# A change to a kernel

A Trainium2 kernel in raw Bass. Each change is traced through the code before it is run; then its result is given, and at the end why.

## The inputs

From the reference program:

~~~python
kernel_name = 'mk_flamingo_gated_d2_seqx_r8_f4b7b9'
~~~

The reference program's inputs, by name, type and shape:

~~~text
x: float32 [8, 256, 128]
ctx_768: float32 [8, 512, 96]
g_xattn: float32 [2]
g_ffn: float32 [2]
L0_xattn_Wq: float32 [128, 1024]
L0_xattn_Wk: float32 [96, 1024]
L0_xattn_Wv: float32 [96, 1024]
L0_xattn_Wo: float32 [1024, 128]
L0_xattn_bo: float32 [128]
L0_xattn_q_down: float32 [128, 32]
L0_xattn_q_up: float32 [32, 1024]
L0_xattn_q_alpha: float32 [1]
L0_xattn_k_down: float32 [96, 32]
L0_xattn_k_up: float32 [32, 1024]
L0_xattn_k_alpha: float32 [1]
L0_xattn_v_down: float32 [96, 32]
L0_xattn_v_up: float32 [32, 1024]
L0_xattn_v_alpha: float32 [1]
L0_xattn_o_down: float32 [1024, 32]
L0_xattn_o_up: float32 [32, 128]
L0_xattn_o_alpha: float32 [1]
L0_xattn_Wk_ipa: float32 [96, 1024]
L0_xattn_Wv_ipa: float32 [96, 1024]
L0_ffn_W1: float32 [8, 512, 128]
L0_ffn_W2: float32 [8, 128, 512]
L0_ffn_Wr: float32 [8, 128]
L1_xattn_Wq: float32 [128, 128]
L1_xattn_bq: float32 [128]
L1_xattn_Wk: float32 [96, 128]
L1_xattn_bk: float32 [128]
L1_xattn_Wv: float32 [96, 128]
L1_xattn_bv: float32 [128]
L1_xattn_Wo: float32 [128, 128]
L1_xattn_bo: float32 [128]
L1_ffn_ew: float32 [6, 3]
L1_ffn_act_w: float32 [6]
L1_ffn_We: float32 [20, 128, 128]
L1_ffn_be: float32 [20, 128]
L1_ffn_Wq: float32 [6, 128, 128]
L1_ffn_Wk: float32 [6, 128, 128]
L1_ffn_Wv: float32 [6, 128, 128]
L1_ffn_Wo: float32 [6, 128, 128]
L1_ffn_ln_g: float32 [128]
L1_ffn_ln_b: float32 [128]
~~~

## The kernel

This version passes the check below. Parts that the changes do not touch are left out, as marked.

~~~python
from contextlib import ExitStack
import numpy as np
import concourse.bass as bass
from concourse import mybir
ALU = mybir.AluOpType
ACT = mybir.ActivationFunctionType
AX = mybir.AxisListType
F32 = mybir.dt.float32
F32R = mybir.dt.float32r
U32 = mybir.dt.uint32
B, N, D, S, CD = 8, 256, 128, 512, 96
TT = N // 128
IPA = 4
SM = S - IPA
# ... lines 15 to 17 left out
H1, DH1 = 8, 16
KT = S // 128
SCALE0, SCALE1 = DH0 ** -0.5, DH1 ** -0.5
RANK = 32
E, DFF = 8, 512
NODES, MAX_PREV = 6, 5
GH = 4
LNS = 4
EPS_LN, EPS_OUT = 1e-5, 1e-6
C_GX, C_GF, C_QA, C_KA, C_VA, C_OA = 0, 2, 4, 5, 6, 7
C_EW, C_AW = 8, 26
# ... lines 29 to 40 left out
    return out
def at(turn, per_turn, k):
    return k if turn is None else turn * per_turn + k
# ... lines 44 to 62 stand in the diff
    ctx = ExitStack()
    with ctx:
        def sb(name, shape, dt=F32, stack=ctx):
            return stack.enter_context(nc.sbuf_tensor(name, shape, dt))
        def sem(name):
            return ctx.enter_context(nc.semaphore(name))
        def dram(name, shape):
            return nc.dram_tensor(name, shape, F32, kind="Internal").ap()
        ps = ctx.enter_context(nc.psum_tensor("ps", [128, 8, 512], F32))
# ... lines 72 to 78 stand in the diff
        x3T_all = sb("x3T_all", [128, B, N])
# ... lines 80 to 86 stand in the diff
        mv = sb("mv", [128, TT, 2])
        st6 = sb("st6", [128, TT, 6])
        rstd = sb("rstd", [128, TT])
        var_e = sb("var_e", [128, TT])
        w_in = sem("w_in")
        apart_tally = sem("apart_tally")
# ... lines 93 to 98 left out
        pool_chain = sem("pool_chain")
# ... lines 100 to 154 left out
        x3T_psum = sem("x3T_psum")
        x3T_done = sem("x3T_done")
        loop_a_done = sem("loop_a_done")
# ... lines 158 to 172 stand in the diff
        wv = sb("wv", [96, ID0], stack=sa)
        wo = sb("wo", [128, PAIRS, D], stack=sa)
        w1T = sb("w1T", [128, E * DFF], stack=sa)
        w2T = sb("w2T", [128, E * DFF // 128, D], stack=sa)
        xw = sb("xw", [128, 4, D], stack=sa)
# ... lines 178 to 180 left out
        probs = sb("probs", [128, 2, KT * N], stack=sa)
# ... lines 182 to 222 left out
        vblk = x3T_all[:, 2:4, :].rearrange("p a b -> p (a b)").rearrange("p (j s c) -> p j s c", s=2, j=PAIRS)
        wqT = x3T_all[:, 4:8, :].rearrange("p a b -> p (a b)").rearrange("p (j c) -> p j c", j=PAIRS)
# ... lines 225 to 227 left out
        kst = k12[0:64, 1, :, :]
        def place_b():
            sa.close()
# ... lines 231 to 258 stand in the diff
        CH_DVE_A = 44
        block = ctx.enter_context(nc.Block())
        N_W, N_MOE, N_B = 22, 2, 8 * NODES
        @block.sync
        def _(sp):
            for dst, src in (
                (cst[:], T["cst"]), (x_all[:, :, :], T["x"].rearrange("b (t p) d -> p (b t) d", p=128)),
# ... lines 266 to 273 left out
            ):
                sp.dma_start(dst, src).then_inc(w_in, 16)
            def load_ctx(b):
                src = T["ctxT"][bass.ds(b, 1)].rearrange("a c s -> (a c) s")
                sp.dma_start(ctxT[:], src).then_inc(ctx_in, 16)
# ... lines 279 to 289 left out
            def bounce(i, last):
                sp.wait_ge(x_lo, at(i, 2, 2))
                sp.dma_start(qx_dram, qx12[:, :, :].bitcast(F32)).then_inc(x_parts_out, 16)
                sp.dma_start(kx_dram, kx12[:, :, :].bitcast(F32)).then_inc(x_parts_out, 16)
                sp.wait_ge(x_parts_out, at(i, 32, 32))
                for s in range(2):
                    for r in range(2):
                        sp.dma_start(qst[32 * s + 16 * r:32 * s + 16 * r + 16].bitcast(F32),
                                     qx_dram[:, s].rearrange("(h d) q -> d h q", h=H1)).then_inc(x_stacks_in, 16)
                        sp.dma_start(kst[32 * r + 16 * s:32 * r + 16 * s + 16].bitcast(F32),
                                     kx_dram[:, s].rearrange("(h d) q -> d h q", h=H1)).then_inc(x_stacks_in, 16)
            with sp.Fori(0, B - 1) as i:
                bounce(i, False)
                sp.wait_ge(ctx_used, at(i, 1, 1))
                load_ctx(i + 1)
            bounce(B - 1, True)
            sp.wait_ge(loop_a_done, 3)
            raw = TB["raw"]
            for c, ((eq, ek, ev), _src) in enumerate(EDGES):
# ... lines 309 to 333 stand in the diff
            g.memset(mxs[:, :, :].bitcast(F32), 0.0)
            g.memset(vpx[:, :, :, :], 0.0)
            g.memset(ones[:], 1.0)
            g.memset(sumsel[:, :, :], 0.0)
            g.memset(pow_c[:], -0.5)
            g.memset(sel4f[:, :, :], 0.0)
            g.memset(sel8f[:, :, :], 0.0)
            g.iota(topi[:, 0, :], [[1, E]], base=0, channel_multiplier=0).then_inc(pool_const, 1)
            pool.wait_ge(pool_const, 1)
            g.tensor_copy(iota8[:], topi[:, 0, :])
            g.memset(sumsel[:, 0, 0:16], 1.0)
            g.memset(sumsel[:, 1, 16:32], 1.0)
            for base in (0, 32, 64, 96):
                last = g.affine_select(out=sel4f[:, :, :], in_=sel4f[:, :, :], compare_op=ALU.not_equal, fill=1.0,
# ... lines 348 to 377 stand in the diff
            pe.wait_ge(w_in, 16 * N_W)
            pe.wait_ge(pool_const, 2)
            for h in range(2):
# ... lines 381 to 412 left out
            def l0(i):
# ... lines 414 to 420 left out
                for n in range(20):
                    bank = 2 + n % 4
# ... lines 423 to 438 left out
                def row_max(h):
                    p0 = 64 * (h % 2)
                    if h >= 1:
                        pe.wait_ge(max_done, at(i, H0, h))
                    if h % GH == 0 and h:
                        pe.wait_ge(nmT_ready, at(i, H0 // GH, h // GH))
                    for t in range(TT):
                        last = mm(ps[:, t, 0:SM], q12[p0:p0 + 64, 0, h // 2, 128 * t:128 * t + 128],
                                  k12[p0:p0 + 64, 0, h // 2, 0:SM], start=True, stop=True)
                    last.then_inc(max_full, 1)
                def maxima_T(gr):
                    pe.wait_ge(nm_parts, at(i, H0 // GH, gr + 1))
                    for t in range(TT):
                        last = pe.transpose(ps[:, 0, 128 * t:128 * t + 128], mxs[:, t, :].bitcast(F32), ident[:])
                    last.then_inc(nmT_psum, 1)
                def scores(h):
                    p0 = 64 * (h % 2)
                    if h % GH == 0:
                        pe.wait_ge(nmT_ready, at(i, H0 // GH, h // GH + 1))
                    if h >= 2:
                        pe.wait_ge(probs_ready, at(i, H0, h - 1))
                    elif h == 0:
                        pe.wait_ge(hi_done, at(i, 20, 20))
                    for k in range(KT):
                        o = ps[:, 2 + 2 * (h % 2) + k // 2, N * (k % 2):N * (k % 2) + N]
                        for n, (a, b) in enumerate(((0, 0), (0, 1), (1, 0))):
                            mm(o, k12[p0:p0 + 64, a, h // 2, 128 * k:128 * k + 128], q12[p0:p0 + 64, b, h // 2, :],
                               start=(n == 0), stop=False)
                        last = mm(o, sel4[p0:p0 + 64, h % GH, :], nmT[p0:p0 + 64, :], start=False, stop=True)
                    last.then_inc(score_full, 1)
# ... lines 469 to 542 left out
            def cross(i):
# ... lines 544 to 565 left out
                def scores(n):
                    h = ORDER8[n]
                    if n >= 2:
                        pe.wait_ge(x_probs_ready, at(i, H1, n - 1))
                    elif n == 0:
                        pe.wait_ge(x_v, at(i, 1, 1))
                    for k in range(KT):
                        o = ps[:, 2 + 2 * (n % 2) + k // 2, N * (k % 2):N * (k % 2) + N]
                        mm(o, kst[:, h, 128 * k:128 * k + 128], qst[:, h, :], start=True, stop=False)
                        last = mm(o, sel8[:, h, :], nmT[0:64, :], start=False, stop=True)
                    last.then_inc(x_score_full, 1)
                def values(n):
                    h = ORDER8[n]
                    c0 = 32 * (h // 2)
                    pe.wait_ge(x_probs_ready, at(i, H1, n + 1))
                    for k in range(KT):
                        pr = probs[:, n % 2, N * k:N * k + N]
                        mm(ps[c0:c0 + 32, 6, 0:N], vpx[:, k, h, :], pr, start=(n < 4 and k == 0),
                           stop=(n >= 4 and k == KT - 1), skip_group_check=True, tile_position=(0, c0))
                        last = mm(ps[c0:c0 + 32, 6, N:2 * N], sumsel[:, h % 2, :], pr, start=False,
                                  stop=(n >= 4 and k == KT - 1), skip_group_check=True, tile_position=(0, c0))
                    last.then_inc(x_pv, 1)
# ... lines 588 to 604 left out
            pe.wait_ge(x3T_done, B + 1)
            mm(ps[:, 5, 0:128], ident[:], ident[:], start=True, stop=True).then_inc(loop_a_done, 1)
            raw, fw, fb = TB["raw"], TB["fw"], TB["fb"]
            pe.wait_ge(w_b_in, 16 * N_B)
            for c in range(NODES):
                if c >= 4:
                    pe.wait_ge(fb_done, c - 3)
                b = c % 4
                for n in range(3):
                    mm(ps[:, b, 128 * n:128 * n + 128], raw[:, c, n, :], raw[:, c, 4 + n, :], start=True, stop=True)
                for n in range(3):
                    last = mm(ps[:, b, 384 + n:385 + n], raw[:, c, 4 + n, :], cst[:, C_BE + EDGES[c][0][n]:C_BE + EDGES[c][0][n] + 1],
                              start=True, stop=True)
                last.then_inc(fb_psum, 1)
            pe.wait_ge(fb_done, NODES)
            for c in range(NODES):
                last = mm(ps[:, 5, c:c + 1], raw[:, c, 7, :], fb[:, c, 2:3], start=True, stop=True)
# ... lines 622 to 704 stand in the diff
            act.wait_ge(w_in, 16 * N_W)
            a.activation(tanh_g[:], cst[:, C_GX:C_GX + 4], ACT.Tanh).then_inc(gates_tanh, 1)
            act.sem_inc(x3T_done, 1)
            def l0(i):
                act.wait_ge(xnT_psum, at(i, 3, 1))
                a.copy(xnT[:], ps[:, 6, 0:N]).then_inc(xnT_ready, 1)
                for n in range(20):
                    act.wait_ge(fill_full, at(i, 20, n + 1))
                    src = ps[:, 2 + n % 4, :]
                    if n < 4:
                        dst = q12[:, 0, 2 * n:2 * n + 2, :].rearrange("p a b -> p (a b)")
                    elif n < 12:
                        dst = k12[:, 0, n - 4, :]
                    else:
                        k, h = divmod(n - 12, 2)
                        dst = v0[:, k, 512 * h:512 * h + 512]
                    a.copy(dst, src).then_inc(hi_done, 1)
                    if n == 5:
                        act.wait_ge(ipa_shifted, at(i, 1, 1))
                        a.activation(pi[:, :, :], pi[:, :, :], ACT.Exp, scale=SCALE0).then_inc(ipa_exp, 1)
                def maxima(gr):
                    act.wait_ge(nmT_psum, at(i, H0 // GH, gr + 1))
                    if gr:
                        act.wait_ge(score_full, at(i, H0, GH * gr))
                    a.copy(nmT[:], ps[:, 0, 0:N]).then_inc(nmT_ready, 1)
# ... lines 730 to 753 left out
            def cross(i):
# ... lines 755 to 766 left out
                a.copy(nmT[:], ps[:, 0, 0:N]).then_inc(x_nmT_ready, 1)
                for n in range(H1):
                    act.wait_ge(x_score_full, at(i, H1, n + 1))
                    if n >= 2:
                        act.wait_ge(x_pv, at(i, H1, n - 1))
                    b = 2 + 2 * (n % 2)
                    a.activation(probs[:, n % 2, :], ps[:, b:b + 2, :].rearrange("p a b -> p (a b)"),
                                 ACT.Exp, scale=SCALE1).then_inc(x_probs_ready, 1)
                act.wait_ge(x3T_psum, at(i, 1, 1))
                a.copy(x3T_all[:, bass.ds(i, 1), :], ps[:, 6, 0:N]).then_inc(x3T_done, 1)
            with act.Fori(0, B) as i:
# ... lines 778 to 780 left out
            act.wait_ge(x3T_done, B + 1)
            a.copy(tanh_g[:, 0:1], tanh_g[:, 0:1]).then_inc(loop_a_done, 1)
# ... lines 783 to 814 stand in the diff
            chain = [0]
            def link(turn, per_turn, base, ins):
                chain[0] += 1
                ins.then_inc(dve_chain, 1)
                dve.wait_ge(dve_chain, at(turn, per_turn, base + chain[0]))
            def plink(ins):
                link(None, 0, 0, ins)
# ... lines 822 to 832 left out
            v.tensor_scalar(tmp128[:], ones[:], cst[:, C_BV:C_BV + 1], None, ALU.mult).then_inc(dve_const, 1)
# ... lines 834 to 867 left out
            def layernorm(i, l, src):
                for t in range(TT):
                    ins = v.bn_stats(st6[:, t, :], src(t))
                lnk(i, ins, apart=True)
                for t in range(TT):
                    ins = v.bn_aggr(mv[:, t, :], st6[:, t, :])
                ins.then_inc(ln_var, 1)
                dve.wait_ge(ln_rstd, at(i, LNS, l + 1))
                for t in range(TT):
                    ins = v.tensor_scalar(xn[:, t, :], src(t), mv[:, t, 0:1], rstd[:, t:t + 1], ALU.subtract, ALU.mult)
                ins.then_inc(xn_ready, 1)
            def l0(i):
# ... lines 880 to 888 left out
                for n in range(12):
# ... lines 890 to 895 left out
                    src = ps[:, 2 + n % 4, :]
# ... lines 897 to 901 left out
                def row_max(h):
                    dve.wait_ge(max_full, at(i, H0, h + 1))
                    ins = v.tensor_reduce(nm[:, :, h:h + 1], ps[:, 0:2, 0:SM], AX.X, ALU.max, negate=True)
                    ins.then_inc(max_done, 1)
                    if h % GH == GH - 1:
                        gr = h // GH
                        dve.wait_ge(max_done, at(i, H0, h + 1))
                        if gr:
                            dve.wait_ge(nmT_psum, at(i, H0 // GH, gr))
                        src = nm[:, :, GH * gr:GH * gr + GH]
                        hi = mxs[:, :, :].rearrange("p t (a b) -> p t a b", a=2)[:, :, :, 0:GH]
                        lo = mxs[:, :, :].rearrange("p t (a b) -> p t a b", a=2)[:, :, :, 32:32 + GH]
                        srcb = src.unsqueeze(2).broadcast_to((128, TT, 2, GH))
                        lnk(i, v.tensor_copy(hi, srcb))
                        v.tensor_tensor(lo, srcb, hi.bitcast(F32), ALU.subtract).then_inc(nm_parts, 1)
# ... lines 917 to 935 left out
            def moe(i):
# ... lines 937 to 943 left out
                for t in range(TT):
                    ins = v.max_index(topi[:, t, :], top[:, t, :], lg[:, t, :])
                lnk(i, ins)
                lnk(i, v.tensor_copy(topf[:, :, :], topi[:, :, :]))
                for t in range(TT):
                    v.tensor_scalar(gate[:, t, :], iota8[:], topf[:, t, 0:1], None, ALU.is_equal)
                    ins = v.tensor_scalar(gate2[:, t, :], iota8[:], topf[:, t, 1:2], None, ALU.is_equal)
# ... lines 951 to 955 left out
                for t in range(TT):
                    ins = v.tensor_scalar(gate[:, t, :], gate[:, t, :], gw[:, 4, t:t + 1], None, ALU.mult)
                lnk(i, ins)
                for t in range(TT):
                    ins = v.scalar_tensor_tensor(gate[:, t, :], gate2[:, t, :], gw[:, 5, t:t + 1], gate[:, t, :], ALU.mult, ALU.add)
                lnk(i, ins)
                def experts(g):
                    dve.wait_ge(w2_done, at(i, 16, 8 * g + 8))
                    for e in range(4 * g, 4 * g + 4):
                        for t in range(TT):
                            y = ps[:, 4 + 2 * g + t, 128 * (e % 4):128 * (e % 4) + 128]
                            ins = v.scalar_tensor_tensor(xs[:, t, :], y, gate[:, t, e:e + 1], xs[:, t, :], ALU.mult, ALU.add)
# ... lines 968 to 977 left out
            def cross(i):
# ... lines 979 to 985 left out
                for h in range(H1):
                    dve.wait_ge(x_max_full, at(i, H1, h + 1))
                    ins = v.tensor_reduce(nm[:, :, h:h + 1], ps[:, 0:2, :], AX.X, ALU.max, negate=True).then_inc(x_max_done, 1)
# ... lines 989 to 1011 left out
            dve.wait_ge(x3_ready, B)
            v.memset(nm[:, 0, 0:1], 0.0).then_inc(loop_a_done, 1)
            raw, fw, fb = TB["raw"], TB["fw"], TB["fb"]
            dve.wait_ge(w_b_in, 16 * N_B)
            for c in range(NODES):
# ... lines 1017 to 1022 left out
                v.tensor_scalar(fw[:, c, 3, :], raw[:, c, 3, :], ew(0), None, ALU.mult)
                v.tensor_scalar(fb[:, c, 3:4], cst[:, C_BE + EDGES[c][0][0]:C_BE + EDGES[c][0][0] + 1], ew(0), None, ALU.mult)
                v.tensor_scalar(fw[:, c, 4, :], raw[:, c, 7, :], aw, None, ALU.mult).then_inc(fb_done, 1)
            dve.wait_ge(fb_psum, NODES + 1)
            for c in range(NODES):
                ins = v.tensor_scalar(fb[:, c, 4:5], ps[:, 5, c:c + 1], cst[:, C_AW + c:C_AW + c + 1], None, ALU.mult)
            ins.then_inc(fb_done, 1)
# ... lines 1030 to 1036 stand in the diff
                if apart:
# ... lines 1038 to 1092 stand in the diff
    I = {k: np.asarray(v) for k, v in inputs.items()}
    tr = lambda a: np.ascontiguousarray(np.swapaxes(a, -1, -2))
    row = lambda a: np.broadcast_to(a.reshape(1, -1), (128, a.size))
# ... lines 1096 to 1124 left out
    for name, a in arrays.items():
        a = np.ascontiguousarray(a)
        feed[f"in_{name}"] = a
        T[name] = nc.dram_tensor(f"in_{name}", a.shape, mybir.dt.from_np(a.dtype), kind="ExternalInput").ap()
# ... lines 1129 to 1132 left out
~~~

## The check

Each version is built for the chip and then run in the instruction-level simulator with its race detector on. The run must end, and the outputs must be finite and agree with the reference within bounds. A version can fail by a data race, a semaphore race, a deadlock, NaN or inf, wrong values, a read of memory that it has not written, or a refusal by the build. The simulator fills memory that was never written with NaN and refuses most reads of bytes that still belong to an earlier tile.

## Change 1, to the kernel above

~~~diff
--- before.py
+++ after.py
@@ -44,19 +44,9 @@
 def wait_apart(eng, tally, sem, value):
     eng.wait_ge(sem, value)
     eng.sem_inc(tally, 1)
-def node_schedule():
-    out = [("proj", 0, 0), ("proj", 1, 0), ("max", 0, 0)]
-    for c in range(NODES):
-        out += [("attend", 0, c), ("max", 1, c), ("node", 0, c)]
-        if c + 1 < NODES:
-            out += [("proj", 0, c + 1)]
-        out += [("attend", 1, c)]
-        if c + 1 < NODES:
-            out += [("max", 0, c + 1)]
-        out += [("node", 1, c)]
-        if c + 1 < NODES:
-            out += [("proj", 1, c + 1)]
-    return out
+ROWS = 4
+STEPS = ROWS * NODES
+TURNS_B = B // ROWS
 ORDER8 = (0, 2, 4, 6, 1, 3, 5, 7)
 def build(nc, T, out):
     EDGES = edges()
@@ -72,7 +62,7 @@
         vw_dram = dram("vw_dram", (B, H0 * IPA, D))
         qx_dram = dram("qx_dram", (128, 2, N))
         kx_dram = dram("kx_dram", (128, 2, S))
-        qk_dram = [dram(f"qk_dram{r}", (128, 2, 2, N)) for r in range(2)]
+        qk_dram = [dram(f"qk_dram{r}", (128, 2, 2, N)) for r in range(ROWS)]
         cst = sb("cst", [128, C_ALL])
         ident = sb("ident", [128, 128])
         x_all = sb("x_all", [128, B * TT, D])
@@ -80,7 +70,7 @@
         tanh_g = sb("tanh_g", [128, 4])
         sel8 = sb("sel8", [64, H1, 128], F32R)
         sumsel = sb("sumsel", [128, 2, 32])
-        sel8f = sb("sel8f", [64, H1, 128])
+        sel8f = sb("sel8f", [128, H1, 128])
         ones = sb("ones", [128, 128])
         pow_c = sb("pow_c", [128, 2])
         gb = sb("gb", [128, 2, D])
@@ -158,15 +148,16 @@
         fb_psum = sem("fb_psum")
         fb_done = sem("fb_done")
         b_node0 = sem("b_node0")
-        two = lambda name: [sem(f"{name}_{r}") for r in range(2)]
-        n_proj, n_hi, n_lo, n_v = two("n_proj"), two("n_hi"), two("n_lo"), two("n_v")
-        n_v_full = two("n_v_full")
-        n_parts_out, n_stacks_in = two("n_parts_out"), two("n_stacks_in")
-        n_max_full, n_max_done = two("n_max_full"), two("n_max_done")
-        n_nm_parts, n_nmT_psum, n_nmT_ready = two("n_nm_parts"), two("n_nmT_psum"), two("n_nmT_ready")
-        n_score_full, n_probs = two("n_score_full"), two("n_probs")
-        n_pv, n_ctxo, n_wo, n_node = two("n_pv"), two("n_ctxo"), two("n_wo"), two("n_node")
-        n_last_T, n_var, n_rstd, n_out, n_stored = two("n_last_T"), two("n_var"), two("n_rstd"), two("n_out"), two("n_stored")
+        rows_in = sem("rows_in")
+        n_proj, n_hi, n_lo, n_v_full, n_v = (sem(n) for n in ("n_proj", "n_hi", "n_lo", "n_v_full", "n_v"))
+        n_parts_out = [sem(f"n_parts_out{r}") for r in range(ROWS)]
+        n_stacks_in = [sem(f"n_stacks_in{r}") for r in range(ROWS)]
+        n_zero, n_max_full, n_max_done = sem("n_zero"), sem("n_max_full"), sem("n_max_done")
+        n_nm_parts, n_nmT_psum, n_nmT = sem("n_nm_parts"), sem("n_nmT_psum"), sem("n_nmT")
+        n_score, n_probs, n_pv = sem("n_score"), sem("n_probs"), sem("n_pv")
+        n_ctxo, n_wo, n_node = sem("n_ctxo"), sem("n_wo"), sem("n_node")
+        last_T, last_var, last_rstd, last_out = sem("last_T"), sem("last_var"), sem("last_rstd"), sem("last_out")
+        stored = [sem(f"stored{r}") for r in range(ROWS)]
         sa = ExitStack()
         wq = sb("wq", [128, ID0], stack=sa)
         wk = sb("wk", [96, ID0], stack=sa)
@@ -231,28 +222,28 @@
             sb_ = ExitStack()
             ctx.enter_context(sb_)
             t = {}
-            def s2(name, shape, dt=F32):
-                t[name] = [sb(f"{name}{r}", shape, dt, stack=sb_) for r in range(2)]
-            t["raw"] = sb("raw_b", [128, NODES, 8, D], stack=sb_)
+            def per_row(name, shape, dt=F32):
+                t[name] = [sb(f"{name}{r}", shape, dt, stack=sb_) for r in range(ROWS)]
             t["fw"] = sb("fw", [128, NODES, 5, D], stack=sb_)
             t["fb"] = sb("fb", [128, NODES, 5], stack=sb_)
-            s2("nodes", [128, NODES + 1, N])
-            s2("qk12", [128, 2, 2, N], F32R)
-            s2("bqst", [64, H1, N], F32R)
-            s2("bkst", [64, H1, N], F32R)
-            s2("vpad", [128, TT, H1, 32])
-            s2("qn", [128, N])
-            s2("bprobs", [128, H1, TT * N])
-            s2("bnm", [128, TT, H1])
-            s2("bmxs", [128, TT, 64], F32R)
-            s2("bnmT", [64, N], F32R)
-            s2("brs", [128, N])
-            s2("bctx", [128, N])
-            s2("o", [128, TT, D])
-            s2("bmv", [128, TT, 2])
-            s2("bst", [128, TT, 6])
-            s2("brstd", [128, TT])
-            s2("bvar", [128, TT])
+            with ExitStack() as under:
+                t["raw"] = sb("raw_b", [128, NODES, 8, D], stack=under)
+            t["probs"] = sb("bprobs", [128, H1, TT * N], stack=sb_)
+            t["rs"] = sb("brs", [128, N], stack=sb_)
+            per_row("nodes", [128, NODES + 1, N])
+            per_row("qk12", [128, 2, 2, N], F32R)
+            per_row("bqst", [128, H1, N], F32R)
+            per_row("bkst", [128, H1, N], F32R)
+            per_row("vpad", [128, TT, H1, 32])
+            per_row("qn", [128, N])
+            per_row("bnm", [128, TT, H1])
+            per_row("bmxs", [128, TT, 128], F32R)
+            per_row("bctx", [128, N])
+            per_row("o", [128, TT, D])
+            per_row("bmv", [128, TT, 2])
+            per_row("bst", [128, TT, 6])
+            per_row("brstd", [128, TT])
+            per_row("bvar", [128, TT])
             return t
         TB = place_b()
         assert TB is not None
@@ -309,25 +300,26 @@
                 for n, src in enumerate((T["WeT"][eq], T["WeT"][ek], T["WeT"][ev], T["We"][eq],
                                          T["bWq"][c], T["bWk"][c], T["bWv"][c], T["bWo"][c])):
                     sp.dma_start(raw[:, c, n, :], src).then_inc(w_b_in, 16)
-            with sp.Fori(0, B // 2) as i:
-                for stage, r, c in node_schedule():
-                    if stage != "proj":
-                        continue
-                    sp.wait_ge(n_lo[r], at(i, NODES, c + 1))
+            for r in range(ROWS):
+                sp.sem_inc(stored[r], 16)
+            with sp.Fori(0, TURNS_B) as i:
+                for s in range(STEPS):
+                    c, r = divmod(s, ROWS)
+                    sp.wait_ge(n_lo, at(i, STEPS, s + 1))
                     sp.dma_start(qk_dram[r], TB["qk12"][r][:, :, :, :].bitcast(F32)).then_inc(n_parts_out[r], 16)
                     sp.wait_ge(n_parts_out[r], at(i, 16 * NODES, 16 * (c + 1)))
-                    for s in range(2):
+                    for p in range(2):
                         for k in range(2):
-                            sp.dma_start(TB["bqst"][r][32 * s + 16 * k:32 * s + 16 * k + 16].bitcast(F32),
-                                         qk_dram[r][:, s, 0].rearrange("(h d) q -> d h q", h=H1)).then_inc(n_stacks_in[r], 16)
-                            sp.dma_start(TB["bkst"][r][32 * k + 16 * s:32 * k + 16 * s + 16].bitcast(F32),
-                                         qk_dram[r][:, s, 1].rearrange("(h d) q -> d h q", h=H1)).then_inc(n_stacks_in[r], 16)
-                for r in range(2):
-                    sp.wait_ge(n_out[r], at(i, 1, 1))
-                    sp.dma_start(out[bass.ds(2 * i + r, 1)].rearrange("a (t p) d -> p (a t) d", p=128),
-                                 TB["o"][r][:, :, :]).then_inc(n_stored[r], 16)
-            for r in range(2):
-                sp.wait_ge(n_stored[r], 16 * (B // 2))
+                            sp.dma_start(TB["bqst"][r][32 * p + 16 * k:32 * p + 16 * k + 16].bitcast(F32),
+                                         qk_dram[r][:, p, 0].rearrange("(h d) q -> d h q", h=H1)).then_inc(n_stacks_in[r], 16)
+                            sp.dma_start(TB["bkst"][r][32 * k + 16 * p:32 * k + 16 * p + 16].bitcast(F32),
+                                         qk_dram[r][:, p, 1].rearrange("(h d) q -> d h q", h=H1)).then_inc(n_stacks_in[r], 16)
+                for r in range(ROWS):
+                    sp.wait_ge(last_out, at(i, ROWS, ROWS + r + 1))
+                    sp.dma_start(out[bass.ds(ROWS * i + r, 1)].rearrange("a (t p) d -> p (a t) d", p=128),
+                                 TB["o"][r][:, :, :]).then_inc(stored[r], 16)
+            for r in range(ROWS):
+                sp.wait_ge(stored[r], 16 * (TURNS_B + 1))
         @block.gpsimd
         def _(pool):
             g = nc.gpsimd
@@ -348,30 +340,37 @@
                                        base=-base, pattern=[[-1, GH], [0, 128]], channel_multiplier=1)
                 last.then_inc(pool_chain, 1)
                 pool.wait_ge(pool_chain, base // 32 + 1)
-            for n, base in enumerate((0, 32)):
+            for n, base in enumerate((0, 32, 64, 96)):
                 last = g.affine_select(out=sel8f[:, :, :], in_=sel8f[:, :, :], compare_op=ALU.not_equal, fill=1.0,
                                        base=-base, pattern=[[-1, H1], [0, 128]], channel_multiplier=1)
                 last.then_inc(pool_chain, 1)
                 pool.wait_ge(pool_chain, 5 + n)
-            g.tensor_copy(sel8[:, :, :], sel8f[:, :, :])
+            g.tensor_copy(sel8[:, :, :], sel8f[0:64, :, :])
             g.tensor_copy(sel4[:, :, :], sel4f[:, :, :]).then_inc(pool_const, 1)
             with pool.Fori(0, B) as i:
                 for l in range(LNS):
                     wait_apart(pool, apart_tally, ln_var, at(i, LNS, l + 1))
                     g.tensor_scalar(var_e[:], mv[:, :, 1], EPS_LN, None, ALU.add).then_inc(pool_chain, 1)
-                    pool.wait_ge(pool_chain, at(i, LNS, 6 + l + 1))
+                    pool.wait_ge(pool_chain, at(i, LNS, 8 + l + 1))
                     g.tensor_tensor(rstd[:], var_e[:], pow_c[:], ALU.pow).then_inc(ln_rstd, 1)
             pool.wait_ge(loop_a_done, 3)
-            for r in range(2):
+            pool.wait_ge(fb_done, NODES + 1)
+            for r in range(ROWS):
                 g.memset(TB["bmxs"][r][:, :, :].bitcast(F32), 0.0)
                 last = g.memset(TB["vpad"][r][:, :, :, :], 0.0)
             last.then_inc(pool_const, 1)
-            with pool.Fori(0, B // 2) as i:
-                for r in range(2):
-                    wait_apart(pool, apart_tally, n_var[r], at(i, 1, 1))
+            with pool.Fori(0, TURNS_B) as i:
+                for s in range(STEPS):
+                    if s < ROWS:
+                        wait_apart(pool, apart_tally, rows_in, at(i, ROWS, ROWS))
+                    else:
+                        wait_apart(pool, apart_tally, n_score, at(i, STEPS * H1, (s - ROWS + 1) * H1))
+                    g.memset(TB["bqst"][s % ROWS][64:128, :, :].bitcast(F32), 0.0).then_inc(n_zero, 1)
+                for r in range(ROWS):
+                    wait_apart(pool, apart_tally, last_var, at(i, ROWS, r + 1))
                     g.tensor_scalar(TB["bvar"][r][:], TB["bmv"][r][:, :, 1], EPS_OUT, None, ALU.add).then_inc(pool_chain, 1)
-                    pool.wait_ge(pool_chain, at(i, 2, 6 + LNS * B + r + 1))
-                    g.tensor_tensor(TB["brstd"][r][:], TB["bvar"][r][:], pow_c[:], ALU.pow).then_inc(n_rstd[r], 1)
+                    pool.wait_ge(pool_chain, at(i, ROWS, 8 + LNS * B + r + 1))
+                    g.tensor_tensor(TB["brstd"][r][:], TB["bvar"][r][:], pow_c[:], ALU.pow).then_inc(last_rstd, 1)
         @block.tensor
         def _(pe):
             mm = pe.matmul
@@ -622,83 +621,109 @@
             last.then_inc(fb_psum, 1)
             pe.wait_ge(fb_done, NODES + 1)
             pe.wait_ge(pool_const, 3)
-            def proj(i, r, c):
+            def proj_qk(i, s):
+                c, r = divmod(s, ROWS)
+                nq, nk, nv = EDGES[c][1]
+                if c == 0:
+                    pe.wait_ge(rows_in, at(i, ROWS, r + 1))
+                else:
+                    pe.wait_ge(n_node, at(i, STEPS, s - ROWS + 1))
+                nodes = TB["nodes"][r]
+                mm(ps[:, 4 + r, 0:N], fw[:, c, 0, :], nodes[:, nq, :], start=True, stop=True)
+                mm(ps[:, 4 + r, N:2 * N], fw[:, c, 1, :], nodes[:, nk, :], start=True, stop=True).then_inc(n_proj, 1)
+            def proj_v(i, s):
+                c, r = divmod(s, ROWS)
                 nq, nk, nv = EDGES[c][1]
                 nodes = TB["nodes"][r]
-                bank = 6 + r
-                if c == 0:
-                    pe.wait_ge(b_node0, at(i, 2, r + 1))
-                else:
-                    pe.wait_ge(n_node[r], at(i, NODES, c))
-                mm(ps[:, bank, 0:N], fw[:, c, 0, :], nodes[:, nq, :], start=True, stop=True)
-                mm(ps[:, bank, N:2 * N], fw[:, c, 1, :], nodes[:, nk, :], start=True, stop=True).then_inc(n_proj[r], 1)
-                pe.wait_ge(n_lo[r], at(i, NODES, c + 1))
+                pe.wait_ge(n_lo, at(i, STEPS, s + 1))
                 for k in range(TT):
-                    mm(ps[:, bank, 128 * k:128 * k + 128], nodes[:, nv, 128 * k:128 * k + 128], fw[:, c, 2, :], start=True, stop=True)
-                mm(ps[:, bank, N:2 * N], fw[:, c, 3, :], nodes[:, nq, :], start=True, stop=True).then_inc(n_v_full[r], 1)
-            last_max = [None]
-            def maxes(i, r, c):
-                pe.wait_ge(n_stacks_in[r], at(i, 128 * NODES, 128 * (c + 1)))
+                    mm(ps[:, 4 + r, 128 * k:128 * k + 128], nodes[:, nv, 128 * k:128 * k + 128], fw[:, c, 2, :], start=True, stop=True)
+                mm(ps[:, 4 + r, N:2 * N], fw[:, c, 3, :], nodes[:, nq, :], start=True, stop=True).then_inc(n_v_full, 1)
+            def row_max(i, s, n):
+                c, r = divmod(s, ROWS)
                 q, k = TB["bqst"][r], TB["bkst"][r]
-                for h in range(H1):
-                    if h >= 2:
-                        pe.wait_ge(n_max_done[r], at(i, NODES * H1, c * H1 + h - 1))
-                    elif last_max[0] is not None:
-                        lr, lc = last_max[0]
-                        pe.wait_ge(n_nmT_ready[lr], at(i, NODES, lc + 1))
+                if n == 0:
+                    pe.wait_ge(n_stacks_in[r], at(i, 128 * NODES, 128 * (c + 1)))
+                    pe.wait_ge(n_zero, at(i, STEPS, s + 1))
+                    if s:
+                        pe.wait_ge(n_nmT, at(i, 2 * STEPS, 2 * s))
+                if H1 * s + n >= 2:
+                    pe.wait_ge(n_max_done, at(i, STEPS * H1, H1 * s + n - 1))
+                for t in range(TT):
+                    last = mm(ps[:, n % 2, N * t:N * t + N], q[:, n, 128 * t:128 * t + 128], k[:, n, :], start=True, stop=True)
+                last.then_inc(n_max_full, 1)
+            def maxima_T(i, s):
+                pe.wait_ge(n_nm_parts, at(i, STEPS, s + 1))
+                for t in range(TT):
+                    last = pe.transpose(ps[:, 0, 128 * t:128 * t + 128], TB["bmxs"][s % ROWS][:, t, :].bitcast(F32), ident[:])
+                last.then_inc(n_nmT_psum, 1)
+            def scores(i, s, n):
+                h = ORDER8[n]
+                q, k = TB["bqst"][s % ROWS], TB["bkst"][s % ROWS]
+                if n % 4 == 0:
+                    pe.wait_ge(n_nmT, at(i, 2 * STEPS, 2 * s + n // 4 + 1))
+                if H1 * s + n >= 2:
+                    pe.wait_ge(n_probs, at(i, STEPS * H1, H1 * s + n - 1))
+                for kt in range(TT):
+                    last = mm(ps[:, 2 + n % 2, N * kt:N * kt + N], k[:, h, 128 * kt:128 * kt + 128], q[:, h, :], start=True, stop=True)
+                last.then_inc(n_score, 1)
+            def values(i, s, half):
+                r = s % ROWS
+                pe.wait_ge(n_probs, at(i, STEPS * H1, H1 * s + 4 * half + 4))
+                if half == 0:
+                    pe.wait_ge(n_v, at(i, STEPS, s + 1))
+                for u in range(2):
+                    for kt in range(TT):
+                        for j in range(4):
+                            h = 2 * j + half
+                            o = ps[32 * j:32 * j + 32, 4 + r, N * u:N * u + N]
+                            w = TB["vpad"][r][:, kt, h, :] if u == 0 else sumsel[:, half, :]
+                            last = mm(o, w, TB["probs"][:, h, N * kt:N * kt + N], start=(half == 0 and u == 0 and kt == 0),
+                                      stop=(half == 1 and kt == TT - 1), skip_group_check=True, tile_position=(0, 32 * j))
+                last.then_inc(n_pv, 1)
+            def through_wo(i, s):
+                c, r = divmod(s, ROWS)
+                pe.wait_ge(n_ctxo, at(i, STEPS, s + 1))
+                mm(ps[:, 4 + r, 0:N], fw[:, c, 4, :], TB["bctx"][r][:], start=True, stop=True).then_inc(n_wo, 1)
+            with pe.Fori(0, TURNS_B) as i:
+                for s in range(ROWS):
+                    proj_qk(i, s)
+                for s in range(ROWS):
+                    proj_v(i, s)
+                for n in range(H1):
+                    row_max(i, 0, n)
+                maxima_T(i, 0)
+                for s in range(STEPS):
+                    def both(n):
+                        scores(i, s, n)
+                        if s + 1 < STEPS:
+                            row_max(i, s + 1, n)
+                    both(0)
+                    both(1)
+                    if s >= 2 and s + 2 < STEPS:
+                        proj_v(i, s + 2)
+                    if s:
+                        values(i, s - 1, 1)
+                    both(2)
+                    both(3)
+                    values(i, s, 0)
+                    both(4)
+                    both(5)
+                    if s:
+                        through_wo(i, s - 1)
+                    both(6)
+                    both(7)
+                    if s and s + 3 < STEPS:
+                        proj_qk(i, s + 3)
+                    if s + 1 < STEPS:
+                        maxima_T(i, s + 1)
+                values(i, STEPS - 1, 1)
+                through_wo(i, STEPS - 1)
+                for r in range(ROWS):
+                    pe.wait_ge(n_node, at(i, STEPS, STEPS - ROWS + r + 1))
                     for t in range(TT):
-                        last = mm(ps[:, h % 2, N * t:N * t + N], q[:, h, 128 * t:128 * t + 128], k[:, h, :], start=True, stop=True)
-                    last.then_inc(n_max_full[r], 1)
-                wait_apart(pe, apart_tally, n_nm_parts[r], at(i, NODES, c + 1))
-                for t in range(TT):
-                    last = pe.transpose(ps[0:64, 0, 128 * t:128 * t + 128], TB["bmxs"][r][:, t, :].bitcast(F32), ident[:])
-                last.then_inc(n_nmT_psum[r], 1)
-                last_max[0] = (r, c)
-            last_att = [None]
-            def attend(i, r, c):
-                q, k, pr = TB["bqst"][r], TB["bkst"][r], TB["bprobs"][r]
-                bank = 6 + r
-                pe.wait_ge(n_nmT_ready[r], at(i, NODES, c + 1))
-                def values(half):
-                    pe.wait_ge(n_probs[r], at(i, NODES * H1, c * H1 + 4 * half + 4))
-                    if half == 0:
-                        pe.wait_ge(n_v[r], at(i, NODES, c + 1))
-                    for s in range(2):
-                        for kt in range(TT):
-                            for j in range(4):
-                                h = 2 * j + half
-                                o = ps[32 * j:32 * j + 32, bank, N * s:N * s + N]
-                                w = TB["vpad"][r][:, kt, h, :] if s == 0 else sumsel[:, half, :]
-                                last = mm(o, w, pr[:, h, N * kt:N * kt + N], start=(half == 0 and s == 0 and kt == 0),
-                                          stop=(half == 1 and kt == TT - 1), skip_group_check=True, tile_position=(0, 32 * j))
-                    last.then_inc(n_pv[r], 1)
-                for n, h in enumerate(ORDER8):
-                    if n >= 4:
-                        pe.wait_ge(n_probs[r], at(i, NODES * H1, c * H1 + n - 3))
-                    elif last_att[0] is not None:
-                        lr, lc = last_att[0]
-                        pe.wait_ge(n_probs[lr], at(i, NODES * H1, lc * H1 + 5 + n))
-                    for kt in range(TT):
-                        o = ps[:, 2 + n % 4, N * kt:N * kt + N]
-                        mm(o, k[:, h, 128 * kt:128 * kt + 128], q[:, h, :], start=True, stop=False)
-                        last = mm(o, sel8[:, h, :], TB["bnmT"][r][:], start=False, stop=True)
-                    last.then_inc(n_score_full[r], 1)
-                    if n == 5:
-                        values(0)
-                values(1)
-                last_att[0] = (r, c)
-            def node(i, r, c):
-                pe.wait_ge(n_ctxo[r], at(i, NODES, c + 1))
-                mm(ps[:, 6 + r, 0:N], fw[:, c, 4, :], TB["bctx"][r][:], start=True, stop=True).then_inc(n_wo[r], 1)
-                if c == NODES - 1:
-                    pe.wait_ge(n_node[r], at(i, NODES, NODES))
-                    for t in range(TT):
-                        last = pe.transpose(ps[:, 6 + r, N + 128 * t:N + 128 * t + 128], TB["nodes"][r][:, NODES, 128 * t:128 * t + 128], ident[:])
-                    last.then_inc(n_last_T[r], 1)
-            with pe.Fori(0, B // 2) as i:
-                last_max[0] = last_att[0] = None
-                for stage, r, c in node_schedule():
-                    {"proj": proj, "max": maxes, "attend": attend, "node": node}[stage](i, r, c)
+                        last = pe.transpose(ps[:, 4 + r, N + 128 * t:N + 128 * t + 128], TB["nodes"][r][:, NODES, 128 * t:128 * t + 128], ident[:])
+                    last.then_inc(last_T, 1)
         @block.scalar
         def _(act):
             a = nc.scalar
@@ -783,32 +808,56 @@
             act.wait_ge(fb_done, NODES + 1)
             act.wait_ge(pool_const, 3)
             fb = TB["fb"]
-            def proj(i, r, c):
-                act.wait_ge(n_proj[r], at(i, NODES, c + 1))
+            for r in range(ROWS):
+                for u in range(2):
+                    a.copy(TB["bkst"][r][64:128, :, 128 * u:128 * u + 128], sel8f[64:128, :, :])
+            act.sem_inc(last_out, ROWS)
+            def hi_parts(i, s):
+                c, r = divmod(s, ROWS)
+                act.wait_ge(n_proj, at(i, STEPS, s + 1))
                 if c:
                     act.wait_ge(n_parts_out[r], at(i, 16 * NODES, 16 * c))
-                qk = TB["qk12"][r]
-                a.activation(qk[:, 0, 0, :], ps[:, 6 + r, 0:N], ACT.Identity, bias=fb[:, c, 0:1])
-                a.activation(qk[:, 0, 1, :], ps[:, 6 + r, N:2 * N], ACT.Identity, bias=fb[:, c, 1:2]).then_inc(n_hi[r], 1)
-                act.wait_ge(n_v_full[r], at(i, NODES, c + 1))
+                for n in range(2):
+                    last = a.activation(TB["qk12"][r][:, 0, n, :], ps[:, 4 + r, N * n:N * n + N], ACT.Identity, bias=fb[:, c, n:n + 1])
+                last.then_inc(n_hi, 1)
+            def v_and_q(i, s):
+                c, r = divmod(s, ROWS)
+                act.wait_ge(n_v_full, at(i, STEPS, s + 1))
                 for o in range(2):
-                    for k in range(TT):
-                        a.copy(TB["vpad"][r][:, k, :, :].rearrange("p (j e) c -> p j e c", e=2)[:, :, o, 16 * o:16 * o + 16],
-                               ps[:, 6 + r, 128 * k:128 * k + 128].rearrange("p (j e c) -> p j e c", e=2, c=16)[:, :, o, :])
-                a.activation(TB["qn"][r][:], ps[:, 6 + r, N:2 * N], ACT.Identity, bias=fb[:, c, 3:4]).then_inc(n_v[r], 1)
-            def maxes(i, r, c):
-                act.wait_ge(n_nmT_psum[r], at(i, NODES, c + 1))
-                a.copy(TB["bnmT"][r][:], ps[0:64, 0, 0:N]).then_inc(n_nmT_ready[r], 1)
-            def attend(i, r, c):
-                for n, h in enumerate(ORDER8):
-                    act.wait_ge(n_score_full[r], at(i, NODES * H1, c * H1 + n + 1))
-                    a.activation(TB["bprobs"][r][:, h, :], ps[:, 2 + n % 4, :], ACT.Exp, scale=SCALE1).then_inc(n_probs[r], 1)
-            with act.Fori(0, B // 2) as i:
-                for r in range(2):
-                    a.copy(TB["nodes"][r][:, 0, :], x3T_all[:, bass.ds(2 * i + r, 1), :]).then_inc(b_node0, 1)
-                for stage, r, c in node_schedule():
-                    if stage != "node":
-                        {"proj": proj, "max": maxes, "attend": attend}[stage](i, r, c)
+                    a.copy(TB["vpad"][r][:, :, :, :].rearrange("p k (j e) c -> p k j e c", e=2)[:, :, :, o, 16 * o:16 * o + 16],
+                           ps[:, 4 + r, 0:TT * D].rearrange("p (k j e c) -> p k j e c", k=TT, e=2, c=16)[:, :, :, o, :])
+                a.activation(TB["qn"][r][:], ps[:, 4 + r, N:2 * N], ACT.Identity, bias=fb[:, c, 3:4]).then_inc(n_v, 1)
+            def maxima(i, s):
+                act.wait_ge(n_nmT_psum, at(i, STEPS, s + 1))
+                for half in range(2):
+                    dst = TB["bqst"][s % ROWS][64:128, :, :].rearrange("p (j e) q -> p j e q", e=2)[:, :, half, :]
+                    src = ps[64:128, 0, 0:N].unsqueeze(1).broadcast_to((64, 4, N))
+                    a.copy(dst, src).then_inc(n_nmT, 1)
+            def exps(i, s, n):
+                act.wait_ge(n_score, at(i, STEPS * H1, H1 * s + n + 1))
+                if s and n % 4 == 0:
+                    act.wait_ge(n_pv, at(i, 2 * STEPS, 2 * s - 1 + n // 4))
+                a.activation(TB["probs"][:, ORDER8[n], :], ps[:, 2 + n % 2, :], ACT.Exp, scale=SCALE1).then_inc(n_probs, 1)
+            with act.Fori(0, TURNS_B) as i:
+                act.wait_ge(last_out, at(i, ROWS, ROWS))
+                for r in range(ROWS):
+                    a.copy(TB["nodes"][r][:, 0, :], x3T_all[:, bass.ds(ROWS * i + r, 1), :]).then_inc(rows_in, 1)
+                for s in range(ROWS):
+                    hi_parts(i, s)
+                for s in range(ROWS):
+                    v_and_q(i, s)
+                maxima(i, 0)
+                for s in range(STEPS):
+                    exps(i, s, 0)
+                    exps(i, s, 1)
+                    if s >= 2 and s + 2 < STEPS:
+                        v_and_q(i, s + 2)
+                    for n in range(2, H1):
+                        exps(i, s, n)
+                    if s and s + 3 < STEPS:
+                        hi_parts(i, s + 3)
+                    if s + 1 < STEPS:
+                        maxima(i, s + 1)
         @block.vector
         def _(dve):
             v = nc.vector
@@ -1030,7 +1079,7 @@
             dve.wait_ge(fb_done, NODES + 1)
             dve.wait_ge(pool_const, 3)
             base_b = chain[0]
-            CHB = 2 * (2 * NODES + 3)
+            CHB = 2 * STEPS + 3 * ROWS
             def lnb(i, ins, apart=False):
                 chain[0] += 1
                 ins.then_inc(dve_chain, 1)
@@ -1038,55 +1087,78 @@
                     wait_apart(dve, apart_tally, dve_chain, at(i, CHB, chain[0]))
                 else:
                     dve.wait_ge(dve_chain, at(i, CHB, chain[0]))
-            def proj(i, r, c):
-                dve.wait_ge(n_hi[r], at(i, NODES, c + 1))
-                qk = TB["qk12"][r]
+            def lo_parts(i, s):
+                c, r = divmod(s, ROWS)
+                dve.wait_ge(n_hi, at(i, STEPS, s + 1))
                 for n in range(2):
-                    ins = v.scalar_tensor_tensor(qk[:, 1, n, :], ps[:, 6 + r, N * n:N * n + N], fb[:, c, n:n + 1],
-                                                 qk[:, 0, n, :].bitcast(F32), ALU.add, ALU.subtract)
-                ins.then_inc(n_lo[r], 1)
-            def maxes(i, r, c):
-                bnm, bmx = TB["bnm"][r], TB["bmxs"][r]
-                for h in range(H1):
-                    dve.wait_ge(n_max_full[r], at(i, NODES * H1, c * H1 + h + 1))
-                    v.tensor_reduce(bnm[:, :, h:h + 1], ps[:, h % 2, :].rearrange("p (t k) -> p t k", t=TT), AX.X, ALU.max,
-                                    negate=True).then_inc(n_max_done[r], 1)
-                dve.wait_ge(n_max_done[r], at(i, NODES * H1, c * H1 + H1))
-                lnb(i, v.tensor_copy(bmx[:, :, 0:H1], bnm[:, :, :]))
-                v.tensor_tensor(bmx[:, :, 32:32 + H1], bnm[:, :, :], bmx[:, :, 0:H1].bitcast(F32), ALU.subtract).then_inc(n_nm_parts[r], 1)
-            def attend(i, r, c):
-                pass
-            def node(i, r, c):
-                dve.wait_ge(n_pv[r], at(i, NODES * 2, c * 2 + 2))
-                rs = TB["brs"][r]
-                lnb(i, v.reciprocal(rs[:], ps[:, 6 + r, N:2 * N]))
-                v.tensor_tensor(TB["bctx"][r][:], ps[:, 6 + r, 0:N], rs[:], ALU.mult).then_inc(n_ctxo[r], 1)
-                dve.wait_ge(n_wo[r], at(i, NODES, c + 1))
-                dve.wait_ge(n_v[r], at(i, NODES, c + 1))
-                v.scalar_tensor_tensor(TB["nodes"][r][:, c + 1, :], ps[:, 6 + r, 0:N], fb[:, c, 4:5], TB["qn"][r][:],
-                                       ALU.add, ALU.add).then_inc(n_node[r], 1)
-                if c == NODES - 1:
-                    dve.wait_ge(n_last_T[r], at(i, 1, 1))
-                    o, bmv = TB["o"][r], TB["bmv"][r]
-                    for t in range(TT):
-                        src = ps[:, 6 + r, N + 128 * t:N + 128 * t + 128]
-                        ins = v.bn_stats(TB["bst"][r][:, t, :], src)
-                    lnb(i, ins, apart=True)
-                    for t in range(TT):
-                        ins = v.bn_aggr(bmv[:, t, :], TB["bst"][r][:, t, :])
-                    ins.then_inc(n_var[r], 1)
-                    dve.wait_ge(n_rstd[r], at(i, 1, 1))
-                    for t in range(TT):
-                        src = ps[:, 6 + r, N + 128 * t:N + 128 * t + 128]
-                        ins = v.tensor_scalar(o[:, t, :], src, bmv[:, t, 0:1], TB["brstd"][r][:, t:t + 1], ALU.subtract, ALU.mult)
-                    lnb(i, ins)
-                    lnb(i, v.tensor_tensor(o[:, :, :], o[:, :, :], gb[:, 0, :].unsqueeze(1).broadcast_to((128, TT, D)), ALU.mult))
-                    v.tensor_tensor(o[:, :, :], o[:, :, :], x_all[:, bass.ds(TT * (2 * i + r), TT), :], ALU.add).then_inc(n_out[r], 1)
-            with dve.Fori(0, B // 2) as i:
-                for stage, r, c in node_schedule():
-                    {"proj": proj, "max": maxes, "attend": attend, "node": node}[stage](i, r, c)
+                    ins = v.scalar_tensor_tensor(TB["qk12"][r][:, 1, n, :], ps[:, 4 + r, N * n:N * n + N], fb[:, c, n:n + 1],
+                                                 TB["qk12"][r][:, 0, n, :].bitcast(F32), ALU.add, ALU.subtract)
+                ins.then_inc(n_lo, 1)
+            def row_max(i, s, n):
+                dve.wait_ge(n_max_full, at(i, STEPS * H1, H1 * s + n + 1))
+                v.tensor_reduce(TB["bnm"][s % ROWS][:, :, n:n + 1], ps[:, n % 2, :].rearrange("p (t k) -> p t k", t=TT), AX.X, ALU.max,
+                                negate=True).then_inc(n_max_done, 1)
+            def nm_split(i, s):
+                bnm, bmx = TB["bnm"][s % ROWS], TB["bmxs"][s % ROWS]
+                dve.wait_ge(n_max_done, at(i, STEPS * H1, H1 * s + H1))
+                lnb(i, v.tensor_copy(bmx[:, :, 64:64 + H1], bnm[:, :, :]))
+                v.tensor_tensor(bmx[:, :, 96:96 + H1], bnm[:, :, :], bmx[:, :, 64:64 + H1].bitcast(F32), ALU.subtract).then_inc(n_nm_parts, 1)
+            def normalize(i, s):
+                r = s % ROWS
+                dve.wait_ge(n_pv, at(i, 2 * STEPS, 2 * s + 2))
+                if s:
+                    dve.wait_ge(n_ctxo, at(i, STEPS, s))
+                lnb(i, v.reciprocal(TB["rs"][:], ps[:, 4 + r, N:2 * N]))
+                v.tensor_tensor(TB["bctx"][r][:], ps[:, 4 + r, 0:N], TB["rs"][:], ALU.mult).then_inc(n_ctxo, 1)
+            def node(i, s):
+                c, r = divmod(s, ROWS)
+                dve.wait_ge(n_wo, at(i, STEPS, s + 1))
+                v.scalar_tensor_tensor(TB["nodes"][r][:, c + 1, :], ps[:, 4 + r, 0:N], fb[:, c, 4:5], TB["qn"][r][:],
+                                       ALU.add, ALU.add).then_inc(n_node, 1)
+            def last_ln(i, r):
+                dve.wait_ge(last_T, at(i, ROWS, r + 1))
+                dve.wait_ge(stored[r], at(i, 16, 16))
+                o, bmv = TB["o"][r], TB["bmv"][r]
+                src = [ps[:, 4 + r, N + 128 * t:N + 128 * t + 128] for t in range(TT)]
+                for t in range(TT):
+                    ins = v.bn_stats(TB["bst"][r][:, t, :], src[t])
+                lnb(i, ins, apart=True)
+                for t in range(TT):
+                    ins = v.bn_aggr(bmv[:, t, :], TB["bst"][r][:, t, :])
+                ins.then_inc(last_var, 1)
+                dve.wait_ge(last_rstd, at(i, ROWS, r + 1))
+                for t in range(TT):
+                    ins = v.tensor_scalar(o[:, t, :], src[t], bmv[:, t, 0:1], TB["brstd"][r][:, t:t + 1], ALU.subtract, ALU.mult)
+                lnb(i, ins)
+                lnb(i, v.tensor_tensor(o[:, :, :], o[:, :, :], gb[:, 0, :].unsqueeze(1).broadcast_to((128, TT, D)), ALU.mult))
+                v.tensor_tensor(o[:, :, :], o[:, :, :], x_all[:, bass.ds(TT * (ROWS * i + r), TT), :], ALU.add).then_inc(last_out, 1)
+            with dve.Fori(0, TURNS_B) as i:
+                for s in range(ROWS):
+                    lo_parts(i, s)
+                for n in range(H1):
+                    row_max(i, 0, n)
+                nm_split(i, 0)
+                for s in range(STEPS):
+                    more = s + 1 < STEPS
+                    for n in range(4 * more):
+                        row_max(i, s + 1, n)
+                    if s:
+                        normalize(i, s - 1)
+                    for n in range(4, 4 + 2 * more):
+                        row_max(i, s + 1, n)
+                    if s:
+                        node(i, s - 1)
+                    for n in range(6, 6 + 2 * more):
+                        row_max(i, s + 1, n)
+                    if more:
+                        nm_split(i, s + 1)
+                    if s and s + 3 < STEPS:
+                        lo_parts(i, s + 3)
+                normalize(i, STEPS - 1)
+                node(i, STEPS - 1)
+                for r in range(ROWS):
+                    last_ln(i, r)
                 assert chain[0] - base_b == CHB, f"CHB = {chain[0] - base_b}"
-_SHAPES = {}
 def kernel(**inputs):
     import concourse.bacc as bacc
     from concourse.bass_utils import run_bass_kernel_spmd
~~~

### Trace

1. Diff, in order.
- `node_schedule` goes. `ROWS`=4, `STEPS`=24, `TURNS_B`=2 arrive.
- `qk_dram` becomes four buffers. `sel8f` grows to 128 partitions.
- Phase B semaphores mostly become shared ones. `n_parts_out`, `n_stacks_in` and `stored` stay per row.
- `raw_b` is closed at once, so `bprobs`, `brs` and `nodes0` overlay it. `bqst` and `bkst` grow to 128 partitions, `bmxs` to 128 columns, and `bnmT` goes.
- SP: `stored` is seeded with 16, and there are 24 steps per turn.
- Pool: two more `affine_select`, chain base 8, an `fb_done` wait, and zeroing of `bqst[64:128]`.
- PE, Act, DVE: a software pipeline on banks 0-1 (maxima), 2-3 (scores) and 4+r (rows). `_SHAPES` goes.

2. Space. New phase B bytes per partition: fw 15360, fb 120, probs 16384, rs 1024, nodes 28672, qk12 16384, bqst and bkst 65536, vpad 8192, qn 4096, bnm 256, bmxs 4096, bctx 4096, o 4096, small ones about 320, in all about 168.6 KB. Printed persistent buffers (x_all 8192, x3T_all 8192, sel8 4096, sel8f 4096, ident, ones, gb and the like) add roughly 27 KB. The Trainium skill's SBUF page gives about 208 KiB usable, which is 212992. The width of `cst` is left out, so the total cannot be formed, but the visible sum leaves about 17 KB.

3. Overlay of `raw_b`: 6·8·128·4 = 24576 B. The next allocations are 16384 + 1024 + 7168 = 24576, exactly its area. Can a new owner write while raw is still read? PE reads raw up to `fb_psum` NODES+1, DVE waits for that, then issues the last `fb_done`. Act's first write to `nodes` or `probs` follows `act.wait_ge(fb_done, NODES + 1)`. DVE's own raw reads precede that increment. The raw loads wait on `loop_a_done` 3. Ordered.

4. Selector. The bases put ones at partitions h, 32+h, 64+h and 96+h. `pool_chain` reaches 4 after `sel4f` and 8 after `sel8f`; the waits `5 + n` give 5..8. Loop A then uses `8 + l + 1`, and phase B `8 + LNS * B + r + 1`. The counts agree. `sel8` takes `sel8f[0:64]`, its old content. Act copies `sel8f[64:128]` into `bkst[64:128]`, same partitions, two 128-column halves, after `pool_const` 3.

5. Maxima folded into the contraction. `bmxs` columns 64..71 hold hi and 96..103 lo, the rest zero. The transpose puts them at partitions 64.. and 96... Act copies `ps[64:128, 0, 0:N]` to even heads, then odd. Head h meets ones only at 64+h and 96+h, so hi+lo is added, as before. `row_max` needs those query rows zero: `n_zero` s+1 is waited at n=0. `bkst` rows are finite constants there. The values are right.

6. Can the zeroing hit live data? For s=4 Pool waits `n_score` 8: all of step 0's scores have completed, and row 0's buffer is free. For s=23 it waits 160, steps 0..19. For s<4 it waits `rows_in` 4 or 8, which in turn 1 follows `last_out` 8. Act's overwrite of the zeros follows `n_nmT_psum`, which follows all eight `n_max_done`. DMA touches partitions 0..63 only. Ordered both ways.

7. Bank 0. At s+1=1, `row_max(…,0)` waits `n_nmT` 2, both Act reads of step 0. For n=1 it waits `n_max_done` 8. `maxima_T` waits `n_nm_parts`, after DVE's last read. Banks 2-3: score n waits for exp n-2 through `H1 * s + n - 1`. No concurrent readers and writers.

8. Bank 4+r. proj_qk is followed by Act hi (`n_proj`), DVE lo (`n_hi`), PE proj_v (`n_lo`), Act v/q (`n_v_full`), values half 0 (`n_v`), DVE (`n_pv`), PE wo (`n_ctxo`), DVE node (`n_wo`), next proj_qk (`n_node`). proj_qk(s+3) uses row (s-1)%4 and waits count s, which is node(s-1). Between values(s,0) and values(s,1) only rows (s+3)%4 and (s-1)%4 are written, never row s%4, so no `start=True` clears its bits. The first matmul in each 32-partition quadrant clears the bank, and the sum half then overwrites on clear bits, as the Trainium skill's PSUM page describes.

9. Single `probs`. exps(s,0) waits `n_pv` 2s-1: both halves to s-2 plus half 0 of s-1, so even heads are free. exps(s,4) waits 2s, so odd heads are free. Single `rs`: normalize(s) waits `n_ctxo` s. The removed `n_v` wait in node is covered, since values half 0 waited for it before `n_pv`.

10. Does the pipeline jam? Middle step s=5. PE: scores 0-1 with row_max(6,0-1), proj_v(7) waiting `n_lo` 8, issued by DVE at the end of iteration 4; values(4,1); pairs 2-3; values(5,0) needs `n_v` 6, from iteration 3; through_wo(4) needs normalize(4), which DVE reaches after row maxima 0..3; node(4) comes after maxima 4,5, already issued by PE. proj_qk(8) waits node(4). Act then does hi_parts(8) before maxima(6), while PE does proj_qk(8) before maxima_T(6) and DVE nm_split(6) before lo_parts(8). No cycle. Coverage: proj_qk 4..23 from s=1..20, proj_v 4..23 from s=2..21. At s=23 the DVE ranges are empty, and the tail does values(23,1) and wo.

11. SP. `qk_dram[r]` is rewritten after `n_lo` of s+4, which follows node(s), which follows the stack DMAs. `qk12` reuse waits `16 * c`; at c=0 of turn 1 the chain through `last_out` covers it. Stacks: 8·16=128 per step.

12. Seeding. `sp.sem_inc(stored[r], 16)` meets DVE's turn-0 wait of 16; turn 1 waits 32, one DMA; the end waits 48. The Trainium skill's DMA rules say a DMA semaphore must be 0 at first DMA use, and this one stands at 16. The printed waits are unambiguous, because the first store follows DVE's pass. Whether a tool enforces that rule is not visible. `last_out` is seeded with 4; SP waits 5..8 and Act 4, then 8. No other increment can meet them.

13. Chain: 24 + 24 + 4·3 = 60 and `CHB` = 48 + 12 = 60. The assertion holds. Operands: the `vpad` copies have three free dimensions with matching shapes (2,4,16). The broadcast PSUM read writes 4-byte SBUF data. Pool touches SBUF only. Output rows 4i+r cover 0..7.

14. `_SHAPES` and the lambda `two` vanish; their possible users in left-out lines are unseen.

15. Forecast: no race, cycle or wrong value follows from the printed lines. The riskiest new access is the `bqst[64:128]` reuse, closed by Pool's `n_score` wait and PE's `n_zero` wait. Residual risk lies in the seeded DMA semaphore and in unseen space. A pass is expected.

Verdict before the run: it passes the check (chance of passing: 80 in 100).

### Result

The version passed the check.

## Why change 1 passed

A near version read memory that it had not written, or went out of bounds:

~~~text
RuntimeError: Attempt to read data for sbuf tensor o0 (id: 106) accessed memory that's potentially conflicting with
  - vpx (line 56, 
~~~

From that version to this one:

~~~diff
--- before.py
+++ after.py
@@ -316,5 +316,5 @@
                                          qk_dram[r][:, p, 1].rearrange("(h d) q -> d h q", h=H1)).then_inc(n_stacks_in[r], 16)
                 for r in range(ROWS):
-                    sp.wait_ge(last_out, at(i, ROWS, r + 1))
+                    sp.wait_ge(last_out, at(i, ROWS, ROWS + r + 1))
                     sp.dma_start(out[bass.ds(ROWS * i + r, 1)].rearrange("a (t p) d -> p (a t) d", p=128),
                                  TB["o"][r][:, :, :]).then_inc(stored[r], 16)
~~~

The fragile place is the output store. `act.sem_inc(last_out, ROWS)` seeds `last_out` with 4, so that the `act.wait_ge(last_out, at(i, ROWS, ROWS))` of turn 0 passes. Every other wait on that semaphore must therefore count from 4. DVE adds one per row after its final write of `o`, reaching 5, 6, 7, 8 in turn 0 and 9 to 12 in turn 1. SP's `at(i, ROWS, ROWS + r + 1)` asks for exactly those values.

The near version asked for `at(i, ROWS, r + 1)`, which is 1 to 4 in turn 0. The seed alone meets all four waits, so no DVE write of `o` stands before the stores. The message fits: the read of `o0` hit bytes that still belonged to `vpx`, a phase A buffer, because nothing had yet written `o0`. The message is cut off and names no instruction. The store from `TB["o"][r]` is the likely reader. In turn 1 the waits 5 to 8 would have been met by turn 0's increments (not run).

The deciding rule comes from the code: a wait on a seeded semaphore proves a producer's work only if its threshold includes the seed. The stop on another tensor's bytes is the checker's rule.

The trace in hindsight. The forecast was right. Step 12 decided it: `last_out` "is seeded with 4; SP waits 5..8", the offset that the near version lacked. It did not say that a lower threshold would send unwritten `o` bytes out, and step 15 called another access the riskiest. The pass settles the open space total of step 2 and, for the build, the names of step 14; both rested on left-out lines. The doubt on `stored` is settled only for the simulator: the code seeds it with 16, while the skill page on DMA says that such a semaphore must be 0 at first DMA use. The chip was not run, and that disagreement stays open.

To carry over. When a change seeds a semaphore so that a first-turn wait passes, recount every other wait on it and check that each threshold meant to prove the current turn's work lies above what the seed and the earlier turns already supply.
